# Completion counting for the per-quarter plane reduction: one fold semaphore per product buffer and one semaphore per GpSimd add stage

A Trainium2 kernel in raw Bass, reviewed for correctness before it was run.

## The reference

~~~python
import numpy as np
import jax
import jax.numpy as jnp
def _softmax(x, axis=-1):
    return jax.nn.softmax(x, axis=axis)
def _gelu(x):
    return jax.nn.gelu(x, approximate=True)
def _silu(x):
    return jax.nn.silu(x)
def _sigmoid(x):
    return jax.nn.sigmoid(x)
def _layernorm(x, axis=-1, eps=1e-05):
    m = jnp.mean(x, axis=axis, keepdims=True)
    v = jnp.var(x, axis=axis, keepdims=True)
    return (x - m) / jnp.sqrt(v + eps)
def _scatter_add(tgt, idx, src, axis=0):
    return tgt.at[idx].add(src)
def _segment_sum(src, seg, n):
    return jax.ops.segment_sum(src, seg, n)
kernel_name = 'mk_conv_preact_d2_conv_nchw256_r4_2b1e96'
def setup_inputs(seed: int=0):
    np.random.seed(seed)
    _w = jnp.asarray
    def _rec_inputs():
        import jax
        import jax.numpy as jnp
        _gk = jax.random.key(seed)
        x = -0.0002091 + 1 * jax.random.normal(jax.random.fold_in(_gk, 1), (32, 64, 56, 56), jnp.float32)
        return x
    x = _rec_inputs()
    def _L0_conv_setup():
        import jax, jax.numpy as jnp
        import numpy as np
        from jax import lax
        EPS = 1e-05
        def _prelu(x, a):
            a = a[None, :, None, None]
            return jnp.where(x >= 0, x, a * x)
        def _bn(x, gamma, beta, mean, var):
            scale = (gamma / jnp.sqrt(var + EPS))[None, :, None, None]
            shift = (beta - gamma * mean / jnp.sqrt(var + EPS))[None, :, None, None]
            return x * scale + shift
        key = jax.random.key(seed)
        ks = jax.random.split(key, 13)
        B, C, H, W = (32, 64, 56, 56)
        O = 64
        return {'x': jax.random.normal(ks[0], (B, C, H, W), jnp.float32), 'dw_weight': jax.random.normal(ks[1], (C, 1, 3, 3), jnp.float32), 'prelu1_a': jax.random.uniform(ks[2], (C,), jnp.float32) * 0.25, 'bn1_gamma': jax.random.uniform(ks[3], (C,), jnp.float32) + 0.5, 'bn1_beta': jax.random.normal(ks[4], (C,), jnp.float32) * 0.1, 'bn1_mean': jax.random.normal(ks[5], (C,), jnp.float32) * 0.1, 'bn1_var': jax.random.uniform(ks[6], (C,), jnp.float32) + 0.5, 'pw_weight': jax.random.normal(ks[7], (O, C), jnp.float32), 'prelu2_a': jax.random.uniform(ks[8], (O,), jnp.float32) * 0.25, 'bn2_gamma': jax.random.uniform(ks[9], (O,), jnp.float32) + 0.5, 'bn2_beta': jax.random.normal(ks[10], (O,), jnp.float32) * 0.1, 'bn2_mean': jax.random.normal(ks[11], (O,), jnp.float32) * 0.1, 'bn2_var': jax.random.uniform(ks[12], (O,), jnp.float32) + 0.5}
    _L0_conv_all = _L0_conv_setup()
    _L0_conv_in = {k: v for k, v in _L0_conv_all.items() if k in ('dw_weight', 'prelu1_a', 'bn1_gamma', 'bn1_beta', 'bn1_mean', 'bn1_var', 'pw_weight', 'prelu2_a', 'bn2_gamma', 'bn2_beta', 'bn2_mean', 'bn2_var')}
    del _L0_conv_all
    def _L1_conv_setup():
        import jax, jax.numpy as jnp
        import numpy as np
        K = 3
        PAD = (K - 1) // 2
        def _extract_patches(x):
            B, C, H, Wd = x.shape
            xp = jnp.pad(x, ((0, 0), (0, 0), (PAD, PAD), (PAD, PAD)))
            patches = jnp.stack([xp[:, :, i:i + H, j:j + Wd] for i in range(K) for j in range(K)], axis=-1)
            return patches
        key = jax.random.key(seed)
        k1, k2, k3 = jax.random.split(key, 3)
        B, C, H, Wd = (4, 64, 32, 32)
        x = jax.random.normal(k1, (B, C, H, Wd), dtype=jnp.float32)
        W = jax.random.normal(k2, (C * K * K, C), dtype=jnp.float32) * (1.0 / np.sqrt(C))
        b = jax.random.normal(k3, (C * K * K,), dtype=jnp.float32) * 0.01
        return {'x': x, 'W': W, 'b': b}
    _L1_conv_all = _L1_conv_setup()
    _L1_conv_in = {k: v for k, v in _L1_conv_all.items() if k in ('W', 'b')}
    del _L1_conv_all
    return {'x': x, 'L0_conv_dw_weight': _L0_conv_in['dw_weight'], 'L0_conv_prelu1_a': _L0_conv_in['prelu1_a'], 'L0_conv_bn1_gamma': _L0_conv_in['bn1_gamma'], 'L0_conv_bn1_beta': _L0_conv_in['bn1_beta'], 'L0_conv_bn1_mean': _L0_conv_in['bn1_mean'], 'L0_conv_bn1_var': _L0_conv_in['bn1_var'], 'L0_conv_pw_weight': _L0_conv_in['pw_weight'], 'L0_conv_prelu2_a': _L0_conv_in['prelu2_a'], 'L0_conv_bn2_gamma': _L0_conv_in['bn2_gamma'], 'L0_conv_bn2_beta': _L0_conv_in['bn2_beta'], 'L0_conv_bn2_mean': _L0_conv_in['bn2_mean'], 'L0_conv_bn2_var': _L0_conv_in['bn2_var'], 'L1_conv_W': _L1_conv_in['W'], 'L1_conv_b': _L1_conv_in['b']}
def reference(x, L0_conv_dw_weight, L0_conv_prelu1_a, L0_conv_bn1_gamma, L0_conv_bn1_beta, L0_conv_bn1_mean, L0_conv_bn1_var, L0_conv_pw_weight, L0_conv_prelu2_a, L0_conv_bn2_gamma, L0_conv_bn2_beta, L0_conv_bn2_mean, L0_conv_bn2_var, L1_conv_W, L1_conv_b):
    import jax
    import jax.numpy as jnp
    def _L0_conv_ref(x, dw_weight, prelu1_a, bn1_gamma, bn1_beta, bn1_mean, bn1_var, pw_weight, prelu2_a, bn2_gamma, bn2_beta, bn2_mean, bn2_var):
        import jax, jax.numpy as jnp
        import numpy as np
        from jax import lax
        EPS = 1e-05
        def _prelu(x, a):
            a = a[None, :, None, None]
            return jnp.where(x >= 0, x, a * x)
        def _bn(x, gamma, beta, mean, var):
            scale = (gamma / jnp.sqrt(var + EPS))[None, :, None, None]
            shift = (beta - gamma * mean / jnp.sqrt(var + EPS))[None, :, None, None]
            return x * scale + shift
        C = x.shape[1]
        residual = x
        h = jnp.sign(x)
        h = jnp.sign(h)
        wd = jnp.sign(dw_weight)
        h = lax.conv_general_dilated(h, wd, window_strides=(1, 1), padding=((1, 1), (1, 1)), dimension_numbers=('NCHW', 'OIHW', 'NCHW'), feature_group_count=C)
        h = _prelu(h, prelu1_a)
        h = _bn(h, bn1_gamma, bn1_beta, bn1_mean, bn1_var)
        h = jnp.sign(h)
        wp = jnp.sign(pw_weight)
        h = jnp.einsum('bchw,oc->bohw', h, wp)
        h = _prelu(h, prelu2_a)
        h = _bn(h, bn2_gamma, bn2_beta, bn2_mean, bn2_var)
        return h + residual
    def _L1_conv_ref(x, W, b):
        import jax, jax.numpy as jnp
        import numpy as np
        K = 3
        PAD = (K - 1) // 2
        def _extract_patches(x):
            B, C, H, Wd = x.shape
            xp = jnp.pad(x, ((0, 0), (0, 0), (PAD, PAD), (PAD, PAD)))
            patches = jnp.stack([xp[:, :, i:i + H, j:j + Wd] for i in range(K) for j in range(K)], axis=-1)
            return patches
        B, C, H, Wd = x.shape
        filters = jnp.einsum('bchw,oc->bohw', x, W) + b[None, :, None, None]
        filters = filters.reshape(B, C, K * K, H, Wd).transpose(0, 1, 3, 4, 2)
        patches = _extract_patches(x)
        return jnp.sum(patches * filters, axis=-1)
    def _gn(v, G=32, eps=1e-05):
        B_, C_, H_, W_ = v.shape
        g = v.reshape(B_, G, C_ // G, H_, W_)
        m = jnp.mean(g, axis=(2, 3, 4), keepdims=True)
        s = jnp.var(g, axis=(2, 3, 4), keepdims=True)
        return ((g - m) / jnp.sqrt(s + eps)).reshape(v.shape)
    def _ln_c(v, eps=1e-06):
        m = jnp.mean(v, axis=1, keepdims=True)
        s = jnp.var(v, axis=1, keepdims=True)
        return (v - m) / jnp.sqrt(s + eps)
    def _ln_t(v, eps=1e-05):
        m = jnp.mean(v, axis=-1, keepdims=True)
        s = jnp.var(v, axis=-1, keepdims=True)
        return (v - m) / jnp.sqrt(s + eps)
    def _to_tokens(v):
        B_, C_, H_, W_ = v.shape
        return v.reshape(B_, C_, H_ * W_).transpose(0, 2, 1)
    def _from_tokens(t, like):
        B_, C_, H_, W_ = like.shape
        return t.transpose(0, 2, 1).reshape(B_, C_, H_, W_)
    x = x + _L0_conv_ref(_gn(x), L0_conv_dw_weight, L0_conv_prelu1_a, L0_conv_bn1_gamma, L0_conv_bn1_beta, L0_conv_bn1_mean, L0_conv_bn1_var, L0_conv_pw_weight, L0_conv_prelu2_a, L0_conv_bn2_gamma, L0_conv_bn2_beta, L0_conv_bn2_mean, L0_conv_bn2_var)
    x = x + _L1_conv_ref(_gn(x), L1_conv_W, L1_conv_b)
    return x
_drawn_inputs = setup_inputs
def setup_inputs(seed=0):
    import zlib
    import numpy as np
    out = dict(_drawn_inputs(seed))
    spreads = {}
    factors = {'L0_conv_bn2_beta': 3.037, 'L0_conv_bn2_mean': 3.323, 'L1_conv_b': 8.0}
    for name, (base, spread) in spreads.items():
        noise = np.random.default_rng([zlib.crc32(name.encode()), seed]).standard_normal(out[name].shape)
        drawn = base * np.exp(spread * noise) if base else spread * noise
        out[name] = jnp.asarray(drawn.astype(out[name].dtype))
    for name, factor in factors.items():
        out[name] = (out[name] * factor).astype(out[name].dtype)
    return out
~~~

## The kernel before

This version failed with a semaphore race:

~~~text
SemaphoreRace: Pool (I-438) waits for semaphore $161 folded >= 16, which can be met by Pool (I-428) (incremented it to 16) and also by Pool (I-436) (incremented it to 32): on hardware the wait may pass after either.
~~~

~~~python
from contextlib import ExitStack
import concourse.bass as bass
from concourse import mybir
F32 = mybir.dt.float32
BF16 = mybir.dt.bfloat16
FP16 = mybir.dt.float16
U32 = mybir.dt.uint32
ALU = mybir.AluOpType
ACT = mybir.ActivationFunctionType
AX = mybir.AxisListType
P = 128
RING = 4
EPS = 1e-5
def preact_involution_kernel(nc, x, dw, a1, gam1, bet1, mu1, var1, pw, a2, gam2, bet2, mu2, var2, W, b, out):
    B, C, H, WD = x.shape
    KK = 9
    NPIX = H * WD
    TILES = B * C // P
    ROWS = 7
    CH = ROWS * WD
    CHUNKS = H // ROWS
    QUARTERS = CHUNKS // 2
    QP = 2 * CH
    QR = 2 * ROWS
    HP, WP = H + 2, WD + 2
    UNITS = QUARTERS * KK
    SLOTS = 3
    ADDS = 4
    BUFS = 3
    PLANES = 8
    PAIR_K = KK - 1
    N_GROUP = 2 * NPIX
    assert P == 2 * C and TILES % RING == 0 and UNITS % SLOTS == 0 and CH <= 512
    x_t = x.rearrange("(n s) c h w -> n (s c) (h w)", s=2)
    out_t = out.rearrange("(n s) c h w -> n (s c) (h w)", s=2)
    with ExitStack() as ctx:
        def sb(name, shape, dt):
            return ctx.enter_context(nc.sbuf_tensor(name, shape, dt))
        def sem(name):
            return ctx.enter_context(nc.semaphore(name))
        xb = sb("xb", [P, RING, NPIX], F32)
        signs = sb("signs", [P, HP, WP], BF16)
        q = sb("q", [P, 2, HP, WP], F32)
        mirror = sb("mirror", [P, 2, QUARTERS, ROWS, WP], F32)
        unused = sb("unused", [P, NPIX], BF16)
        ab = sb("ab", [P, 2, 2, CH], BF16)
        prod = sb("prod", [P, BUFS, PLANES, QP], F32)
        ob = sb("ob", [P, 2, QP], F32)
        st = sb("st", [P, RING, 28], F32)
        ident = sb("ident", [P, P], FP16)
        ident_bf = sb("ident_bf", [P, P], BF16)
        pw_k = sb("pw_k", [P, P], BF16)
        dw_diag = sb("dw_diag", [P, KK, P], BF16)
        pw_block = sb("pw_block", [P, P], BF16)
        pw_a = sb("pw_a", [P, P], BF16)
        pw_b = sb("pw_b", [P, P], BF16)
        ident_sg = sb("ident_sg", [P, P], BF16)
        pw_a_sg = sb("pw_a_sg", [P, P], BF16)
        pw_b_sg = sb("pw_b_sg", [P, P], BF16)
        ident_f32 = sb("ident_f32", [P, P], F32)
        w_t = sb("w_t", [P, KK, C], F32)
        bias = sb("bias", [P, KK], F32)
        col = sb("col", [P, 30], F32)
        minus_half = sb("minus_half", [P, 2], F32)
        minus_k_terms = sb("minus_k_terms", [P, 1], BF16)
        dws = sb("dws", [P, KK], F32)
        RAW = KK * C + C + 2 * KK + 10
        raw = prod[:, 0, 0, 0:RAW]
        LARGE = KK * C + KK
        w_raw, b_raw = raw[:, 0:KK * C], raw[:, KK * C:LARGE]
        pw_raw, dw_raw = raw[:, LARGE:LARGE + C], raw[:, LARGE + C:LARGE + C + KK]
        prm = raw[:, RAW - 10:RAW]
        tap_ps = ctx.enter_context(nc.psum_tensor("tap_ps", [P, SLOTS, 2, 512], F32))
        dw_ps = ctx.enter_context(nc.psum_tensor("dw_ps", [P, 512], F32))
        pw_ps = ctx.enter_context(nc.psum_tensor("pw_ps", [P, 512], F32))
        A1, GAM1, BET1, MU1, VAR1, A2, GAM2, BET2, MU2, VAR2 = range(10)
        (RS1, RS2,
         S1, SA, T1, S2, T2,
         SG, NTAU, A_SC, B_SC, A_BI, B_BI,
         HALF_T0, NEG_HALF_T0, KEEP_A, KEEP_B, STEP_A, STEP_B, W_A, W_B,
         TMP, VE1, VE2,
         SGD, NEG_D, S2_SG, NEG_K, NEG_DK, Z_BI) = range(30)
        SUM0, SH0, NM0, SQ0, SHV0, VAR0, RP0, R0, ZS, ZB, INVZ, RATIO, NEG_ZS, HALF_B = range(14)
        SUM1, SH1, NM1, SQ1, SHV1, VARIANCE1, RP1, QS, QB, B4, INV1, QS_ZS, MEAN1, CEN1 = range(14, 28)
        sums = sb("sums", [P, 2, CHUNKS], F32)
        scaled = sb("scaled", [P, CHUNKS], F32)
        def c_(n):
            return col[:, n:n + 1]
        def two(n):
            return col[:, n:n + 2]
        def p_(n):
            return prm[:, n:n + 1]
        params_in, bn2_in, weights_in = sem("params_in"), sem("bn2_in"), sem("weights_in")
        w_in, w_both_in = sem("w_in"), sem("w_both_in")
        ident_ready, pads_ready, half_ready = sem("ident_ready"), sem("pads_ready"), sem("half_ready")
        pool_set, dve_set, act_set = sem("pool_set"), sem("dve_set"), sem("act_set")
        var_eps_ready, rs_ready, signs_ready = sem("var_eps_ready"), sem("rs_ready"), sem("signs_ready")
        bias_ready, w_turned, pw_turned, k_ready, pwk_ready = sem("bias_ready"), sem("w_turned"), sem("pw_turned"), sem("k_ready"), sem("pwk_ready")
        consts_ready, w_copied = sem("consts_ready"), sem("w_copied")
        x_loaded = [sem(f"x_loaded{i}") for i in range(RING)]
        sum0_done, nm0_done, sq0_done, var0_done, r0_done = sem("sum0_done"), sem("nm0_done"), sem("sq0_done"), sem("var0_done"), sem("r0_done")
        signs_done, inv_z_done, ratio_done = sem("signs_done"), sem("inv_z_done"), sem("ratio_done")
        sum1_done, nm1_done, sq1_done, var1_done, r1_done = sem("sum1_done"), sem("nm1_done"), sem("sq1_done"), sem("var1_done"), sem("r1_done")
        shuffled = [sem(f"shuffled_{name}") for name in ("mean0", "var0", "mean1", "var1")]
        pow0_done, pow1_done, r0_step, r1_step = sem("pow0_done"), sem("pow1_done"), sem("r0_step"), sem("r1_step")
        last_summed = sem("last_summed")
        q_done, inverse_done, b4_done = sem("q_done"), sem("inverse_done"), sem("b4_done")
        mirrored = [sem("mirrored0"), sem("mirrored1")]
        dw_ready, ab_done, pw_ready, relu_done, h_ready, x1_done = (
            sem("dw_ready"), sem("ab_done"), sem("pw_ready"), sem("relu_done"), sem("h_ready"), sem("x1_done"))
        taps_ready, prod_done, added = sem("taps_ready"), sem("prod_done"), sem("added")
        folded, paired = sem("folded"), sem("paired")
        stored = [sem("stored0"), sem("stored1")]
        def wait(eng, s, value):
            if value > 0:
                eng.wait_ge(s, value)
        class Tile:
            def __init__(self, n):
                self.n, self.slot, self.par = n, n % RING, n % 2
                self.first, self.last = n == 0, n == TILES - 1
            def count(self, per, plus=0):
                return self.n * per + plus
            def rounds(self, per=16):
                return (self.n // RING + 1) * per
        def program(step):
            for i in range(-3, TILES + 1):
                step(*(Tile(i + d) if 0 <= i + d < TILES else None for d in range(-1, 4)))
        def quarter(t, qq):
            return t.n * QUARTERS + qq
        def planes(g):
            return [prod[:, g % BUFS, n, :] for n in range(PLANES)]
        def due(u, delay, first, every, count, now, later):
            for piece in range(count):
                at = first + every * piece + delay
                tile = now if at < UNITS else later
                if tile and at % UNITS == u:
                    yield tile, piece
        def chunks_due(u, delay, mid, front):
            return due(u, delay, FIRST_CHUNK, CHUNK_EVERY, CHUNKS, front, mid)
        def quarters_due(u, delay, done, taps):
            return due(u, delay, 0, KK, QUARTERS, taps, done)
        def rows3(ap):
            return ap.rearrange("p (a b) -> p a b", b=WD)
        block = ctx.enter_context(nc.Block())
        @block.sync
        def _(sp):
            for n, v in enumerate((a1, gam1, bet1, mu1, var1)):
                sp.dma_start(prm[0:C, n:n + 1], v.rearrange("(c a) -> c a", a=1)).then_inc(params_in, 16)
            sp.dma_start(pw_raw[0:C, :], pw).then_inc(params_in, 16)
            sp.dma_start(dw_raw[0:C, :], dw.rearrange("c a i j -> c (a i j)")).then_inc(params_in, 16)
            sp.dma_start(xb[:, 0, :], x_t[0]).then_inc(x_loaded[0], 16)
            sp.dma_start(w_raw[0:C, :].rearrange("c (k i) -> c k i", k=KK), W.rearrange("(c k) i -> c k i", k=KK)).then_inc(w_in, 16)
            sp.dma_start(b_raw[0:C, :], b.rearrange("(c k) -> c k", k=KK)).then_inc(w_in, 16)
            sp.wait_ge(params_in, 16 * 7)
            sp.wait_ge(bn2_in, 16 * 5)
            sp.dma_start(raw[C:P, LARGE:RAW], raw[0:C, LARGE:RAW]).then_inc(weights_in, 16)
            sp.wait_ge(w_in, 16 * 2)
            sp.dma_start(raw[C:P, 0:LARGE], raw[0:C, 0:LARGE]).then_inc(w_both_in, 16)
            def store(t, qq):
                if t.last and qq == QUARTERS - 1:
                    sp.wait_ge(last_summed, 4)
                else:
                    wait(sp, added, ADDS * (quarter(t, qq) + 1))
                sp.dma_start(out_t[t.n, :, qq * QP:(qq + 1) * QP],
                             ob[:, qq % 2, :]).then_inc(stored[qq % 2], 16)
            def mirror_half(t, half):
                wait(sp, q_done, t.count(2, half + 1))
                for side in range(2):
                    own, other = slice(side * C, side * C + C), slice(P - C - side * C, P - side * C)
                    for qq in range(half * 2, half * 2 + 2):
                        first = (2 * qq + side) * ROWS + 1
                        sp.dma_start(mirror[own, t.par, qq, :, :], q[other, t.par, first:first + ROWS, :]).then_inc(mirrored[half], 16)
            def step(done, taps, mid, front, load):
                if load and not load.first:
                    wait(sp, q_done, load.count(2, -6))
                    sp.dma_start(xb[:, load.slot, :],
                                 x_t[load.n]).then_inc(x_loaded[load.slot], 16)
                for u in range(UNITS):
                    for t, qq in quarters_due(u, OUT_DELAY + 1, done, taps):
                        store(t, qq)
                    for half in range(2):
                        if mid and u == Q_AT[half] + 1:
                            if half == 0:
                                wait(sp, taps_ready, mid.count(UNITS, -UNITS))
                            mirror_half(mid, half)
            program(step)
            for s in stored:
                sp.wait_ge(s, 16 * 2 * TILES)
        @block.gpsimd
        def _(pool):
            pool.memset(minus_half[:], -0.5).then_inc(pool_set, 1)
            pool.memset(ident[:], 0.0).then_inc(pool_set, 1)
            for n, v in enumerate((a2, gam2, bet2, mu2, var2)):
                pool.dma_start(prm[0:C, 5 + n:6 + n], v.rearrange("(c a) -> c a", a=1)).then_inc(bn2_in, 16)
            pool.memset(pw_block[:], 0.0).then_inc(half_ready, 1)
            pool.wait_ge(pool_set, 2)
            pool.affine_select(out=ident[:], in_=ident[:], compare_op=ALU.not_equal, fill=1.0, base=0,
                               pattern=[[-1, P]], channel_multiplier=1).then_inc(ident_ready, 1)
            pool.wait_ge(var_eps_ready, 1)
            pool.tensor_tensor(col[:, RS1:RS2 + 1], col[:, VE1:VE2 + 1], minus_half[:], ALU.pow).then_inc(rs_ready, 1)
            pool.wait_ge(consts_ready, 1)
            def s_(t, n):
                return st[:, t.slot, n:n + 1]
            def rstd(t, shuf, own, other, var, var_done, power, pow_done):
                wait(pool, shuf, t.count(1, 1))
                pool.tensor_scalar(s_(t, var), s_(t, own), s_(t, other), EPS * N_GROUP, ALU.add, ALU.add).then_inc(var_done, 1)
                wait(pool, var_done, t.count(1, 1))
                pool.tensor_tensor(s_(t, power), s_(t, var), minus_half[:, 0:1], ALU.pow).then_inc(pow_done, 1)
            def rstd0(t):
                rstd(t, shuffled[1], SQ0, SHV0, VAR0, var0_done, RP0, pow0_done)
            def rstd1(t):
                rstd(t, shuffled[3], SQ1, SHV1, VARIANCE1, var1_done, RP1, pow1_done)
            def add(dst, a, c):
                return pool.tensor_tensor(dst, a, c, ALU.add).then_inc(added, 1)
            def fold(t, qq):
                g = quarter(t, qq)
                wait(pool, prod_done, KK * g + 6)
                pool.dma_start(prod[:, g % BUFS, 3:6, :], prod[:, g % BUFS, 0:3, :], accum_op=ALU.add,
                               max_dma_last_dim=6 * QP).then_inc(folded, 16)
            def add67(t, qq):
                g = quarter(t, qq)
                pr = planes(g)
                pool.wait_ge(paired, g + 1)
                add(pr[6], pr[6], pr[7])
            def add45(t, qq):
                g = quarter(t, qq)
                pr = planes(g)
                pool.wait_ge(folded, 16 * (g + 1))
                add(pr[4], pr[4], pr[5])
            def add36(t, qq):
                g = quarter(t, qq)
                pr = planes(g)
                pool.wait_ge(added, ADDS * g + 1)
                add(pr[3], pr[3], pr[6])
            def final(t, qq):
                g = quarter(t, qq)
                pr = planes(g)
                wait(pool, stored[qq % 2], t.count(16 * 2, 16 * (qq // 2)))
                pool.wait_ge(added, ADDS * g + 3)
                add(ob[:, qq % 2, :], pr[3], pr[4])
            def step(done, taps, mid, front, load):
                for u in range(UNITS):
                    for what, delay in ((fold, FOLD_DELAY), (add67, ADD67_DELAY), (add45, ADD45_DELAY), (add36, ADD36_DELAY),
                                        (final, OUT_DELAY)):
                        for t, qq in quarters_due(u, delay, done, taps):
                            if not (t.last and qq == QUARTERS - 1):
                                what(t, qq)
                    if front and u == R0_AT:
                        rstd0(front)
                    if mid and u == R1_AT:
                        rstd1(mid)
            program(step)
        @block.tensor
        def _(pe):
            pe.wait_ge(ident_ready, 1)
            pe.wait_ge(signs_ready, 3)
            pe.matmul(dw_ps[:, 0:P], pw_block[:], ident_bf[:], start=True, stop=True)
            pe.matmul(dw_ps[:, P:2 * P], pw_block[:], ident_sg[:], start=True, stop=True).then_inc(pw_turned, 1)
            pe.wait_ge(pwk_ready, 1)
            pe.matmul(pw_ps[:, 0:1], pw_k[:], minus_k_terms[:], start=True, stop=True).then_inc(k_ready, 1)
            pe.wait_ge(consts_ready, 1)
            def turn_w():
                pe.wait_ge(bias_ready, 1)
                for k in range(KK):
                    for side in range(2):
                        own = slice(side * C, side * C + C)
                        last = pe.matmul(tap_ps[own, 0, k // 8, (k % 8) * C:(k % 8) * C + C], w_raw[own, k * C:k * C + C],
                                         ident_f32[own, own], start=True, stop=True)
                last.then_inc(w_turned, 1)
            def unit(t, u):
                qq, k = divmod(u, KK)
                before = t.count(UNITS, u - SLOTS)
                if before % KK == PAIR_K:
                    wait(pe, paired, before // KK + 1)
                else:
                    wait(pe, prod_done, before + 1)
                for half in range(2):
                    if u == half * UNITS // 2:
                        pe.wait_ge(mirrored[half], t.count(64, 64))
                for out_side in range(2):
                    for side in range(2):
                        own, to = slice(side * C, side * C + C), slice(out_side * C, out_side * C + C)
                        first = (2 * qq + side) * ROWS + 1
                        moving = q[own, t.par, first:first + ROWS, 1:1 + WD] if side == out_side else mirror[own, t.par, qq, :, 1:1 + WD]
                        mm = pe.matmul(rows3(tap_ps[to, u % SLOTS, side, 0:CH]), w_t[own, k, :], moving, start=True, stop=True)
                mm.then_inc(taps_ready, 1)
            def depthwise(t, c, taps):
                if c == 0 and taps.start == 0:
                    pe.wait_ge(signs_done, t.count(1, 1))
                if taps.start == 0:
                    wait(pe, ab_done, t.count(CHUNKS, c))
                for k in taps:
                    dy, dx = divmod(k, 3)
                    for side in range(2):
                        own = slice(side * C, side * C + C)
                        mm = pe.matmul(rows3(dw_ps[own, 0:CH]), dw_diag[own, k, own],
                                       signs[own, c * ROWS + dy:c * ROWS + dy + ROWS, dx:dx + WD],
                                       start=(k == 0), stop=(k == KK - 1))
                if taps.stop == KK:
                    mm.then_inc(dw_ready, 1)
            def pointwise(t, c):
                pe.wait_ge(ab_done, t.count(CHUNKS, c + 1))
                wait(pe, x1_done, t.count(CHUNKS, c))
                for n, pw_n in enumerate((pw_a, pw_b)):
                    for side in range(2):
                        own = slice(side * C, side * C + C)
                        mm = pe.matmul(pw_ps[own, 0:CH], pw_n[own, own], ab[own, c % 2, n, :], start=(n == 0), stop=(n == 1))
                mm.then_inc(pw_ready, 1)
            def add_h(t, c):
                pe.wait_ge(relu_done, t.count(CHUNKS, c + 1))
                for n, pw_n in enumerate((pw_a_sg, pw_b_sg)):
                    for side in range(2):
                        own = slice(side * C, side * C + C)
                        mm = pe.matmul(pw_ps[own, 0:CH], pw_n[own, own], ab[own, c % 2, n, :], start=False, stop=(n == 1),
                                       skip_group_check=True)
                mm.then_inc(h_ready, 1)
            def step(done, taps, mid, front, load):
                for u in range(UNITS):
                    if mid and mid.first and u == TURN_AT:
                        turn_w()
                    if taps and taps.first and u == 0:
                        pe.wait_ge(w_copied, 1)
                    if taps:
                        unit(taps, u)
                    for t, c in chunks_due(u, 0, mid, front):
                        depthwise(t, c, range(0, 5))
                    for t, c in chunks_due(u, 1, mid, front):
                        depthwise(t, c, range(5, KK))
                    for t, c in chunks_due(u, PW_DELAY, mid, front):
                        pointwise(t, c)
                    for t, c in chunks_due(u, ADD_H_DELAY, mid, front):
                        add_h(t, c)
            program(step)
        @block.scalar
        def _(act):
            def acts(o, i, f, **kw):
                return nc.scalar.activation(o, i, f, **kw)
            act.wait_ge(weights_in, 16)
            act.wait_ge(half_ready, 1)
            acts(dws[:], dw_raw, ACT.Sign).then_inc(act_set, 1)
            acts(pw_block[0:C, 0:C], pw_raw[0:C, :], ACT.Sign)
            acts(pw_block[C:P, C:P], pw_raw[C:P, :], ACT.Sign).then_inc(signs_ready, 1)
            def s_(t, n):
                return st[:, t.slot, n:n + 1]
            def conv_act(t, c):
                act.wait_ge(dw_ready, t.count(CHUNKS, c + 1))
                wait(act, h_ready, t.count(CHUNKS, c - 1))
                acts(ab[:, c % 2, 0, :], dw_ps[:, 0:CH], ACT.Sign, scale=c_(A_SC), bias=c_(A_BI))
                acts(ab[:, c % 2, 1, :], dw_ps[:, 0:CH], ACT.Sign, scale=c_(B_SC), bias=c_(B_BI)).then_inc(ab_done, 1)
            def relu_act(t, c):
                act.wait_ge(pw_ready, t.count(CHUNKS, c + 1))
                acts(pw_ps[:, 0:CH], pw_ps[:, 0:CH], ACT.Relu, scale=c_(NEG_D), bias=c_(NEG_DK)).then_inc(relu_done, 1)
            def sum0(t):
                act.wait_ge(x_loaded[t.slot], t.rounds())
                wait(act, sq1_done, t.count(1, -1))
                acts(unused[:], xb[:, t.slot, :], ACT.Copy, scale=-1.0 / N_GROUP, accum_out=s_(t, SUM0)).then_inc(sum0_done, 1)
            def square0(t):
                act.wait_ge(shuffled[0], t.count(1, 1))
                acts(s_(t, NM0), s_(t, SUM0), ACT.Identity, bias=s_(t, SH0)).then_inc(nm0_done, 1)
                act.wait_ge(nm0_done, t.count(1, 1))
                acts(unused[:], xb[:, t.slot, :], ACT.Square, bias=s_(t, NM0), accum_out=s_(t, SQ0)).then_inc(sq0_done, 1)
            def sum1(t):
                act.wait_ge(x1_done, t.count(CHUNKS, CHUNKS))
                wait(act, sum1_done, t.count(1, 0))
                acts(scaled[:], sums[:, t.par, :], ACT.Identity, scale=s_(t, NEG_ZS), bias=s_(t, HALF_B),
                     accum_out=s_(t, SUM1)).then_inc(sum1_done, 1)
            def square1(t, front):
                act.wait_ge(shuffled[2], t.count(1, 1))
                acts(s_(t, NM1), s_(t, SUM1), ACT.Identity, bias=s_(t, SH1)).then_inc(nm1_done, 1)
                act.wait_ge(nm1_done, t.count(2, 1))
                acts(s_(t, CEN1), s_(t, ZB), ACT.Identity, bias=s_(t, NM1)).then_inc(nm1_done, 1)
                act.wait_ge(nm1_done, t.count(2, 2))
                if front:
                    act.wait_ge(sq0_done, front.count(1, 1))
                else:
                    wait(act, sq1_done, t.count(1, 0))
                acts(unused[:], xb[:, t.slot, :], ACT.Square, scale=s_(t, ZS), bias=s_(t, CEN1), accum_out=s_(t, SQ1)).then_inc(sq1_done, 1)
            def sign0(t):
                wait(act, dw_ready, t.count(CHUNKS))
                acts(signs[:, 1:1 + H, 1:1 + WD], rows3(xb[:, t.slot, :]), ACT.Sign, bias=s_(t, NM0)).then_inc(signs_done, 1)
            def scales0(t):
                act.wait_ge(pow0_done, t.count(1, 1))
                acts(s_(t, R0), s_(t, RP0), ACT.Copy, scale=float(N_GROUP) ** 0.5)
                acts(s_(t, ZS), s_(t, RP0), ACT.Copy, scale=float(N_GROUP) ** 0.5, bias=1.0).then_inc(r0_step, 1)
                act.wait_ge(r0_step, t.count(1, 1))
                acts(s_(t, ZB), s_(t, NM0), ACT.Identity, scale=s_(t, R0), bias=c_(Z_BI))
                acts(s_(t, NEG_ZS), s_(t, ZS), ACT.Copy, scale=-1.0 / N_GROUP).then_inc(r0_done, 1)
                act.wait_ge(r0_done, t.count(1, 1))
                acts(s_(t, HALF_B), s_(t, ZB), ACT.Copy, scale=-0.5 / CHUNKS)
            def q_pass(t):
                if t.first:
                    act.wait_ge(bias_ready, 1)
                act.wait_ge(pow1_done, t.count(1, 1))
                acts(s_(t, QS), s_(t, RP1), ACT.Copy, scale=float(N_GROUP) ** 0.5).then_inc(r1_step, 1)
                acts(s_(t, MEAN1), s_(t, NM1), ACT.Copy, scale=-1.0)
                act.wait_ge(r1_step, t.count(1, 1))
                acts(s_(t, QS_ZS), s_(t, QS), ACT.Copy, scale=s_(t, ZS))
                acts(s_(t, QB), s_(t, CEN1), ACT.Copy, scale=s_(t, QS)).then_inc(r1_done, 1)
                act.wait_ge(r1_done, t.count(1, 1))
                wait(act, prod_done, t.count(UNITS, -UNITS))
            def q_half(t, half):
                a, z = half * H // 2, (half + 1) * H // 2
                acts(q[:, t.par, 1 + a:1 + z, 1:1 + WD], rows3(xb[:, t.slot, :])[:, a:z, :], ACT.Identity,
                     scale=s_(t, QS_ZS), bias=s_(t, QB)).then_inc(q_done, 1)
            def centre_bias(t):
                act.wait_ge(inverse_done, t.count(1, 1))
                acts(s_(t, B4), s_(t, INV1), ACT.Identity, bias=bias[:, 4:5]).then_inc(b4_done, 1)
            sum0(Tile(0))
            square0(Tile(0))
            act.wait_ge(pads_ready, 2)
            sign0(Tile(0))
            act.wait_ge(consts_ready, 1)
            def step(done, taps, mid, front, load):
                for u in range(UNITS):
                    for t, c in chunks_due(u, AB_DELAY, mid, front):
                        conv_act(t, c)
                    for t, c in chunks_due(u, PW_DELAY, mid, front):
                        relu_act(t, c)
                    if front:
                        for at, what in ((SUM0_AT, sum0), (SQUARE0_AT, square0), (SIGN0_AT, sign0), (SCALES0_AT, scales0)):
                            if u == at and not (front.first and what is not scales0):
                                what(front)
                    if mid and u == SUM1_AT:
                        sum1(mid)
                    if mid and u == B4_AT + 1:
                        centre_bias(mid)
                    if mid and u == SQUARE1_AT:
                        square1(mid, front)
                    if mid and u == Q_AT[0]:
                        q_pass(mid)
                    for half in range(2):
                        if mid and u == Q_AT[half]:
                            q_half(mid, half)
            program(step)
        @block.vector
        def _(dve):
            v = nc.vector
            steps = [0]
            def then(ins):
                steps[0] += 1
                ins.then_inc(dve_set, 1)
                dve.wait_ge(dve_set, steps[0])
            def s_(t, n):
                return st[:, t.slot, n:n + 1]
            PAIR = [i ^ 1 for i in range(32)]
            def shuffle(t, ready, own, other, shuf):
                wait(dve, ready, t.count(1, 1))
                v.stream_shuffle(s_(t, other), s_(t, own), PAIR).then_inc(shuf, 1)
            def mean0(t):
                shuffle(t, sum0_done, SUM0, SH0, shuffled[0])
            def var0(t):
                shuffle(t, sq0_done, SQ0, SHV0, shuffled[1])
            def mean1(t):
                shuffle(t, sum1_done, SUM1, SH1, shuffled[2])
            def var1(t):
                shuffle(t, sq1_done, SQ1, SHV1, shuffled[3])
            v.memset(signs[:], 0.0).then_inc(pads_ready, 1)
            v.memset(q[:], 0.0).then_inc(pads_ready, 1)
            dve.wait_ge(weights_in, 16)
            v.tensor_scalar(c_(VE1), p_(VAR1), EPS, None, ALU.add)
            v.tensor_scalar(c_(VE2), p_(VAR2), EPS, None, ALU.add).then_inc(var_eps_ready, 1)
            dve.wait_ge(ident_ready, 1)
            then(v.tensor_scalar(c_(SGD), p_(A2), 1.0, -2.0, ALU.is_gt, ALU.mult))
            then(v.tensor_scalar(c_(SGD), c_(SGD), 1.0, None, ALU.add))
            v.tensor_scalar(ident_sg[:], ident[:], c_(SGD), None, ALU.mult).then_inc(signs_ready, 1)
            v.tensor_copy(ident_bf[:], ident[:]).then_inc(signs_ready, 1)
            dve.wait_ge(act_set, 1)
            for k in range(KK):
                v.tensor_scalar(dw_diag[:, k, :], ident[:], dws[:, k:k + 1], None, ALU.mult)
            dve.wait_ge(rs_ready, 1)
            for g, be, mu, rs, s, t in ((GAM1, BET1, MU1, RS1, S1, T1), (GAM2, BET2, MU2, RS2, S2, T2)):
                then(v.tensor_tensor(c_(s), p_(g), c_(rs), ALU.mult))
                then(v.tensor_tensor(c_(TMP), c_(s), p_(mu), ALU.mult))
                then(v.tensor_tensor(c_(t), p_(be), c_(TMP), ALU.subtract))
            then(v.tensor_tensor(c_(SA), c_(S1), p_(A1), ALU.mult))
            mean0(Tile(0))
            then(v.tensor_scalar(c_(SG), c_(S1), 0.0, 2.0, ALU.is_ge, ALU.mult))
            then(v.tensor_scalar(c_(SG), c_(SG), -1.0, None, ALU.add))
            then(v.tensor_scalar(c_(NTAU), c_(SA), 0.0, -2.0, ALU.is_ge, ALU.mult))
            then(v.tensor_scalar(c_(NTAU), c_(NTAU), 1.0, None, ALU.add))
            then(v.tensor_tensor(two(A_SC), two(S1), two(SG), ALU.mult))
            then(v.tensor_scalar(two(A_BI), two(SG), c_(T1), None, ALU.mult))
            then(v.tensor_scalar(c_(HALF_T0), c_(T1), 0.0, 0.5, ALU.is_equal, ALU.mult))
            v.tensor_scalar(c_(NEG_HALF_T0), c_(HALF_T0), -1.0, None, ALU.mult)
            v.tensor_scalar(two(KEEP_A), two(A_BI), 0.0, None, ALU.is_le)
            v.tensor_scalar(c_(TMP), c_(HALF_T0), -1.0, 1.0, ALU.mult, ALU.add)
            then(v.tensor_scalar(two(STEP_A), two(A_SC), 0.0, c_(HALF_T0), ALU.not_equal, ALU.mult))
            v.tensor_scalar(two(W_A), two(SG), c_(TMP), None, ALU.mult)
            v.scalar_tensor_tensor(c_(A_BI), c_(A_SC), c_(NEG_HALF_T0), c_(A_BI), ALU.mult, ALU.add)
            then(v.scalar_tensor_tensor(c_(B_BI), c_(B_SC), c_(HALF_T0), c_(B_BI), ALU.mult, ALU.add))
            v.tensor_tensor(two(A_SC), two(A_SC), two(KEEP_A), ALU.mult)
            v.tensor_tensor(two(STEP_A), two(STEP_A), two(SG), ALU.mult)
            then(v.tensor_scalar(c_(NEG_K), c_(T1), 0.0, None, ALU.is_gt))
            then(v.scalar_tensor_tensor(c_(NEG_K), c_(T1), 0.0, c_(NEG_K), ALU.is_lt, ALU.subtract))
            then(v.tensor_tensor(c_(NEG_K), c_(NEG_K), c_(STEP_A), ALU.add))
            then(v.tensor_tensor(minus_k_terms[:], c_(NEG_K), c_(STEP_B), ALU.add))
            then(v.tensor_scalar(c_(NEG_D), p_(A2), -1.0, None, ALU.add))
            then(v.tensor_tensor(c_(NEG_D), c_(NEG_D), c_(SGD), ALU.mult))
            v.tensor_tensor(c_(S2_SG), c_(S2), c_(SGD), ALU.mult)
            dve.wait_ge(pw_turned, 1)
            v.tensor_copy(pw_k[:], dw_ps[:, 0:P]).then_inc(pwk_ready, 1)
            v.tensor_scalar(pw_a[:], dw_ps[:, 0:P], c_(W_A), None, ALU.mult)
            v.tensor_scalar(pw_b[:], dw_ps[:, 0:P], c_(W_B), None, ALU.mult)
            v.tensor_scalar(pw_a_sg[:], dw_ps[:, P:2 * P], c_(W_A), None, ALU.mult)
            v.tensor_scalar(pw_b_sg[:], dw_ps[:, P:2 * P], c_(W_B), None, ALU.mult)
            dve.wait_ge(k_ready, 1)
            then(v.tensor_copy(c_(NEG_K), pw_ps[:, 0:1]))
            v.tensor_tensor(c_(NEG_DK), c_(NEG_D), c_(NEG_K), ALU.mult)
            then(v.tensor_tensor(c_(TMP), c_(NEG_K), c_(S2), ALU.mult))
            v.tensor_tensor(c_(Z_BI), c_(T2), c_(TMP), ALU.add).then_inc(consts_ready, 1)
            dve.wait_ge(consts_ready, 1)
            dve.wait_ge(pads_ready, 2)
            var0(Tile(0))
            dve.wait_ge(w_both_in, 16)
            v.tensor_copy(ident_f32[:], ident[:])
            v.tensor_copy(bias[:], b_raw).then_inc(bias_ready, 1)
            def copy_w():
                dve.wait_ge(w_turned, 1)
                v.tensor_copy(w_t[:, 0:8, :].rearrange("p k c -> p (k c)"), tap_ps[:, 0, 0, :])
                v.tensor_copy(w_t[:, 8, :], tap_ps[:, 0, 1, 0:C]).then_inc(w_copied, 1)
            def inv_z(t):
                dve.wait_ge(r0_step, t.count(1, 1))
                v.reciprocal(s_(t, INVZ), s_(t, ZS)).then_inc(inv_z_done, 1)
            def ratio(t):
                dve.wait_ge(inv_z_done, t.count(1, 1))
                v.tensor_tensor(s_(t, RATIO), s_(t, INVZ), c_(S2_SG), ALU.mult).then_inc(ratio_done, 1)
            def x1_sum(t, c):
                if c == 0:
                    dve.wait_ge(ratio_done, t.count(1, 1))
                dve.wait_ge(h_ready, t.count(CHUNKS, c + 1))
                xc = xb[:, t.slot, c * CH:(c + 1) * CH]
                v.scalar_tensor_tensor(xc, pw_ps[:, 0:CH], s_(t, RATIO), xc, ALU.mult, ALU.add,
                                       accum_out=sums[:, t.par, c:c + 1]).then_inc(x1_done, 1)
            def centre_bias(t):
                wait(dve, r1_step, t.count(1, 1))
                v.reciprocal(s_(t, INV1), s_(t, QS)).then_inc(inverse_done, 1)
            def product(t, u):
                qq, k = divmod(u, KK)
                dy, dx = divmod(k, 3)
                if u == 0:
                    dve.wait_ge(q_done, t.count(2, 2))
                if u == 4:
                    dve.wait_ge(b4_done, t.count(1, 1))
                g = quarter(t, qq)
                if k == 0:
                    wait(dve, folded, 16 * (g - BUFS + 1))
                if k == 3:
                    wait(dve, added, ADDS * (g - BUFS + 1))
                dve.wait_ge(taps_ready, t.count(UNITS, u + 1))
                r = qq * QR + dy
                psum = tap_ps[:, u % SLOTS, :, 0:CH]
                place = psum if k == PAIR_K else prod[:, g % BUFS, k, :].rearrange("p (j n) -> p j n", j=2)
                v.scalar_tensor_tensor(
                    place.rearrange("p j (a b) -> p j a b", b=WD),
                    psum.rearrange("p j (a b) -> p j a b", b=WD),
                    s_(t, B4) if k == 4 else bias[:, k:k + 1],
                    q[:, t.par, r:r + QR, dx:dx + WD].rearrange("p (j a) b -> p j a b", j=2),
                    ALU.add, ALU.mult).then_inc(prod_done, 1)
            def pair(t, qq):
                g = quarter(t, qq)
                dve.wait_ge(prod_done, KK * (g + 1))
                into = prod[:, g % BUFS, PLANES - 1, :].rearrange("p (j n) -> p j n", j=2)
                v.scalar_tensor_tensor(into, tap_ps[:, (KK * g + PAIR_K) % SLOTS, :, 0:CH], s_(t, MEAN1), into,
                                       ALU.add, ALU.add).then_inc(paired, 1)
            def last_quarter(t):
                ob_n, g = (QUARTERS - 1) % 2, quarter(t, QUARTERS - 1)
                pr = prod[:, g % BUFS, :, :]
                dve.wait_ge(paired, g + 1)
                v.tensor_tensor(pr[:, 0:3, :], pr[:, 0:3, :], pr[:, 3:6, :], ALU.add).then_inc(last_summed, 1)
                dve.wait_ge(last_summed, 1)
                v.tensor_tensor(pr[:, 0:2, :], pr[:, 0:2, :], pr[:, 6:8, :], ALU.add).then_inc(last_summed, 1)
                dve.wait_ge(last_summed, 2)
                v.tensor_tensor(pr[:, 0, :], pr[:, 0, :], pr[:, 1, :], ALU.add).then_inc(last_summed, 1)
                dve.wait_ge(last_summed, 3)
                dve.wait_ge(stored[ob_n], t.count(16 * 2, 16))
                v.tensor_tensor(ob[:, ob_n, :], pr[:, 2, :], pr[:, 0, :], ALU.add).then_inc(last_summed, 1)
            def step(done, taps, mid, front, load):
                for u in range(UNITS):
                    if mid and mid.first and u == TURN_AT + 2:
                        copy_w()
                    for t, c in chunks_due(u, X1_DELAY, mid, front):
                        x1_sum(t, c)
                    if taps:
                        product(taps, u)
                    for t, qq in quarters_due(u, KK, done, taps):
                        pair(t, qq)
                    for at, who, what in ((MEAN0_AT, front, mean0), (VAR0_AT, front, var0), (MEAN1_AT, mid, mean1),
                                          (VAR1_AT, mid, var1), (B4_AT, mid, centre_bias),
                                          (INV_Z_AT, front, inv_z), (RATIO_AT, front, ratio)):
                        if u == at and who and not (who.first and what in (mean0, var0)):
                            what(who)
            program(step)
            last_quarter(Tile(TILES - 1))
FIRST_CHUNK = 13
CHUNK_EVERY = 4
PW_DELAY = 6
AB_DELAY = 2
X1_DELAY = 9
ADD_H_DELAY = 8
TURN_AT = 27
SUM0_AT = 1
MEAN0_AT = 1
SQUARE0_AT = 5
VAR0_AT = 7
R0_AT = 9
SIGN0_AT = 9
SCALES0_AT = 14
INV_Z_AT = 19
RATIO_AT = 20
SUM1_AT = 18
MEAN1_AT = 15
SQUARE1_AT = 18
VAR1_AT = 21
R1_AT = 23
Q_AT = (23, 26)
B4_AT = 29
FOLD_DELAY = 6
ADD67_DELAY = 11
ADD45_DELAY = 18
ADD36_DELAY = 20
OUT_DELAY = 22
_INS = ["x", "L0_conv_dw_weight", "L0_conv_prelu1_a", "L0_conv_bn1_gamma", "L0_conv_bn1_beta", "L0_conv_bn1_mean",
        "L0_conv_bn1_var", "L0_conv_pw_weight", "L0_conv_prelu2_a", "L0_conv_bn2_gamma", "L0_conv_bn2_beta",
        "L0_conv_bn2_mean", "L0_conv_bn2_var", "L1_conv_W", "L1_conv_b"]
def kernel(**inputs):
    import numpy as _np
    import concourse.bacc as _bacc
    from concourse import mybir as _mybir
    from concourse.bass_utils import run_bass_kernel_spmd as _run
    nc = _bacc.Bacc("TRN2", target_bir_lowering=False, num_devices=1)
    arrays, args = {}, []
    for name in _INS:
        a = _np.ascontiguousarray(inputs[name])
        arrays[f"in_{name}_dram"] = a
        args.append(nc.dram_tensor(f"in_{name}_dram", a.shape, _mybir.dt.from_np(a.dtype), kind="ExternalInput").ap())
    shape = inputs["x"].shape
    args.append(nc.dram_tensor("out_0_dram", shape, _mybir.dt.from_np(_np.dtype("float32")), kind="ExternalOutput").ap())
    preact_involution_kernel(nc, *args)
    r = _run(nc, [arrays], core_ids=[0])
    return r.results[0]["out_0_dram"]
~~~

## The change

The eight planes of each quarter but the last are reduced by one accumulating DMA, which folds planes 0 to 2 onto 3 to 5, and by four GpSimd adds. The change gives each of the three product buffers its own fold semaphore, so that a wait names exactly one DMA even while the folds of several quarters are in flight. The shared `added` count is replaced by `summed67`, `summed45`, `summed36` and `summed`, so each consumer of an add waits for that add's own semaphore. The arithmetic and the schedule stay as they were.

~~~diff
--- before.py
+++ after.py
@@ -24,13 +24,12 @@
     QR = 2 * ROWS
     HP, WP = H + 2, WD + 2
     UNITS = QUARTERS * KK
     SLOTS = 3
-    ADDS = 4
+    N_GROUP = 2 * NPIX
     BUFS = 3
     PLANES = 8
     PAIR_K = KK - 1
-    N_GROUP = 2 * NPIX
     assert P == 2 * C and TILES % RING == 0 and UNITS % SLOTS == 0 and CH <= 512
     x_t = x.rearrange("(n s) c h w -> n (s c) (h w)", s=2)
     out_t = out.rearrange("(n s) c h w -> n (s c) (h w)", s=2)
     with ExitStack() as ctx:
@@ -107,10 +106,11 @@
         q_done, inverse_done, b4_done = sem("q_done"), sem("inverse_done"), sem("b4_done")
         mirrored = [sem("mirrored0"), sem("mirrored1")]
         dw_ready, ab_done, pw_ready, relu_done, h_ready, x1_done = (
             sem("dw_ready"), sem("ab_done"), sem("pw_ready"), sem("relu_done"), sem("h_ready"), sem("x1_done"))
-        taps_ready, prod_done, added = sem("taps_ready"), sem("prod_done"), sem("added")
-        folded, paired = sem("folded"), sem("paired")
+        taps_ready, prod_done = sem("taps_ready"), sem("prod_done")
+        summed67, summed45, summed36, summed = sem("summed67"), sem("summed45"), sem("summed36"), sem("summed")
+        folded, paired = [sem(f"folded{i}") for i in range(BUFS)], sem("paired")
         stored = [sem("stored0"), sem("stored1")]
         def wait(eng, s, value):
             if value > 0:
                 eng.wait_ge(s, value)
@@ -159,9 +159,9 @@
             def store(t, qq):
                 if t.last and qq == QUARTERS - 1:
                     sp.wait_ge(last_summed, 4)
                 else:
-                    wait(sp, added, ADDS * (quarter(t, qq) + 1))
+                    sp.wait_ge(summed, quarter(t, qq) + 1)
                 sp.dma_start(out_t[t.n, :, qq * QP:(qq + 1) * QP],
                              ob[:, qq % 2, :]).then_inc(stored[qq % 2], 16)
             def mirror_half(t, half):
                 wait(sp, q_done, t.count(2, half + 1))
@@ -209,36 +209,35 @@
             def rstd0(t):
                 rstd(t, shuffled[1], SQ0, SHV0, VAR0, var0_done, RP0, pow0_done)
             def rstd1(t):
                 rstd(t, shuffled[3], SQ1, SHV1, VARIANCE1, var1_done, RP1, pow1_done)
-            def add(dst, a, c):
-                return pool.tensor_tensor(dst, a, c, ALU.add).then_inc(added, 1)
             def fold(t, qq):
                 g = quarter(t, qq)
                 wait(pool, prod_done, KK * g + 6)
                 pool.dma_start(prod[:, g % BUFS, 3:6, :], prod[:, g % BUFS, 0:3, :], accum_op=ALU.add,
-                               max_dma_last_dim=6 * QP).then_inc(folded, 16)
+                               max_dma_last_dim=6 * QP).then_inc(folded[g % BUFS], 16)
             def add67(t, qq):
                 g = quarter(t, qq)
                 pr = planes(g)
                 pool.wait_ge(paired, g + 1)
-                add(pr[6], pr[6], pr[7])
+                pool.tensor_tensor(pr[6], pr[6], pr[7], ALU.add).then_inc(summed67, 1)
             def add45(t, qq):
                 g = quarter(t, qq)
                 pr = planes(g)
-                pool.wait_ge(folded, 16 * (g + 1))
-                add(pr[4], pr[4], pr[5])
+                pool.wait_ge(folded[g % BUFS], 16 * (g // BUFS + 1))
+                pool.tensor_tensor(pr[4], pr[4], pr[5], ALU.add).then_inc(summed45, 1)
             def add36(t, qq):
                 g = quarter(t, qq)
                 pr = planes(g)
-                pool.wait_ge(added, ADDS * g + 1)
-                add(pr[3], pr[3], pr[6])
+                pool.wait_ge(summed67, g + 1)
+                pool.tensor_tensor(pr[3], pr[3], pr[6], ALU.add).then_inc(summed36, 1)
             def final(t, qq):
                 g = quarter(t, qq)
                 pr = planes(g)
                 wait(pool, stored[qq % 2], t.count(16 * 2, 16 * (qq // 2)))
-                pool.wait_ge(added, ADDS * g + 3)
-                add(ob[:, qq % 2, :], pr[3], pr[4])
+                pool.wait_ge(summed45, g + 1)
+                pool.wait_ge(summed36, g + 1)
+                pool.tensor_tensor(ob[:, qq % 2, :], pr[3], pr[4], ALU.add).then_inc(summed, 1)
             def step(done, taps, mid, front, load):
                 for u in range(UNITS):
                     for what, delay in ((fold, FOLD_DELAY), (add67, ADD67_DELAY), (add45, ADD45_DELAY), (add36, ADD36_DELAY),
                                         (final, OUT_DELAY)):
@@ -542,11 +541,11 @@
                 if u == 4:
                     dve.wait_ge(b4_done, t.count(1, 1))
                 g = quarter(t, qq)
                 if k == 0:
-                    wait(dve, folded, 16 * (g - BUFS + 1))
+                    wait(dve, folded[g % BUFS], 16 * (g // BUFS))
                 if k == 3:
-                    wait(dve, added, ADDS * (g - BUFS + 1))
+                    wait(dve, summed, g - BUFS + 1)
                 dve.wait_ge(taps_ready, t.count(UNITS, u + 1))
                 r = qq * QR + dy
                 psum = tap_ps[:, u % SLOTS, :, 0:CH]
                 place = psum if k == PAIR_K else prod[:, g % BUFS, k, :].rearrange("p (j n) -> p j n", j=2)
~~~

## The check

The check is the build for the chip, then a run in the instruction-level simulator with its race detector on. The run must end, and the outputs must be finite and agree with the reference within bounds. The ways it can end:

A. it passes
B. a data race: two accesses to the same memory (SBUF, PSUM or DRAM) that nothing orders, a PSUM bank conflict among them
C. a semaphore race: a wait that different increments can meet, or an increment or clear that is not ordered with a wait and can change what the wait sees
D. deadlock or hang: instructions wait on each other for ever, whether the build finds the cycle, the simulator stops, or the run times out
E. NaN or inf turns up in an output or on the way
F. wrong values: finite, but they differ from the reference by more than the check allows
G. a read of memory that was never written or still holds another tile's data, or an access out of bounds
H. the build refuses the kernel: no space, an operand or instruction that the hardware rules do not allow, or a check of the builder such as low-precision accumulation
I. the chip stops the program with an error

## The review, before the run

Sizes: TILES = 16, UNITS = 36, four quarters per tile, so g runs from 0 to 63. Positions below are in units, counted from the start of quarter g at 9g.

**Fold semaphores (the reported fault).** Fold g is issued at 9g+6 and increments `folded[g % BUFS]`. The next fold on that semaphore is g+3, at 9g+33. Between them, at 9g+18, the same GpSimd stream runs `pool.wait_ge(folded[g % BUFS], 16 * (g // BUFS + 1))`. Fold g has therefore landed before fold g+3 is issued, and at most one DMA is in flight per semaphore. This is the one-semaphore-per-slot rule of the Trainium skill's DMA page.

The Vector wait `16 * (g // BUFS)` names fold g-3. Fold g cannot run ahead of it, because `wait(pool, prod_done, KK * g + 6)` needs products that follow that wait. At g = 3 the value is 16. At g = 63 it is 336, and folds 0, 3, …, 60 make 21 increments of 16. Fold 63 is skipped and nothing waits for it.

**Add order.** At position 20 the loop issues `add67(g+1)` before `add36(g)`. A single count with `ADDS * g + 3` would have let `final` pass before `add36(g)`. With four semaphores, `add36` waits `summed67 >= g+1`, and `final` waits for both `summed45` and `summed36` at g+1. Each is incremented once per quarter, in order, by GpSimd alone. `add36` also needs the folded plane 3, and the stream has already passed `add45(g)`'s fold wait at 9g+18.

**Reuse of `prod`.**
- The products in planes 0–2 are read only by the fold, except in the last quarter, and k = 0 waits for fold g-3.
- Planes 3–7 are guarded at k = 3 by `summed >= g - BUFS + 1`, which is final g-3. That final implies `add45`, `add36` and, through it, `add67`.
- At g = 63 the value is 61, and 63 finals exist.
- The fold writes planes 3–5 while Vector writes 6 and 7, so there is no overlap.

**`ob`.** `store` waits `summed >= g+1`. `final` waits for the previous store of the same parity before it writes. The last quarter waits `stored[1] >= 496` on Vector, and SP waits `last_summed` 4.

**Other DMA counts past the first tile.** `mirrored[half]` takes 64 per tile, so the next tile's copies must not start before TensorE's wait. `q_pass(t+1)` needs `pow1_done`, hence `var1` at unit 21. On Vector that follows `product(t, 21)`, hence unit 21 on TensorE, after both mirrored waits (units 0 and 18). This holds for the last tile, where `front` is None. `x_loaded` is per slot and guarded by `q_done`.

**Deadlock.**
- Product k = 3 of quarter g sits at 9g+3 and needs final g-3 at 9g-5. That needs store g-5 (SP at 9g-22) and pairs up to g-2 (Vector at 9g-9).
- `add67(g+1)` at 9g+20 needs `pair(g+1)` at 9g+18, which needs fold g-1 at 9g-3 and final g-2 at 9g+4.
- `mean1` at Vector unit 15 waits for `sum1` at ScalarE unit 18. ScalarE needs TensorE only to unit 14, and TensorE needs products up to 11.
- No wait closes a cycle.

**PSUM.** Unit 9g+11 waits for `paired` and the others for `prod_done`, so the slot holding the in-place k = 8 product is not overwritten. This code is unchanged.

**Numerics.** The fold gives 3+0, 4+1, 5+2. The adds give 6+7, 4+5, 3+6 and 3+4, so all eight planes are counted once. `pair` puts tap 8 and the mean into plane 7, and `B4` restores the centred residual. The last quarter sums the same planes on Vector.

**Names and space.** No use of `ADDS`, `added` or `add(` remains. `N_GROUP` still follows `NPIX`. Five more semaphores fit, and SBUF is unchanged.

**Least trust:** the steady state after the first quarter, since the earlier run stopped there. The specific line is the accumulating DMA with `max_dma_last_dim=6 * QP`, though it is unchanged but for its semaphore and already built.

Chances: A 0.85, B 0.04, C 0.04, D 0.02, E 0.005, F 0.03, G 0.005, H 0.005, I 0.005.

Forecast: A

## The result

The version passed the check. It also gave the right result on a Trainium2 chip.

## Why

**The reported race.** The earlier tool message names a GpSimd wait for `folded >= 16` that two increments could meet, one to 16 and one to 32. Only `add45` of quarter 0 waits on GpSimd for that value, so the increments are those of folds 0 and 1. In units from the start of quarter 0, fold 0 is issued at 6, fold 1 at 15, and the wait stands at 18. Both DMAs could therefore be in flight on one semaphore.

The new version uses `.then_inc(folded[g % BUFS], 16)`. The nearest folds that share fold g's semaphore are g-3 and g+3. Fold g+3 is issued at 9g+33, and `pool.wait_ge(folded[g % BUFS], 16 * (g // BUFS + 1))` stands earlier in the same stream, at 9g+18. So one fold at most is in flight per semaphore.

A second order gives the same result. Fold g+3 waits for six products of its quarter. The one with k = 3 waits for `summed`, that is, for final g.

**The Vector side.** `wait(dve, folded[g % BUFS], 16 * (g // BUFS))` asks for fold g-3. Fold g cannot add to the count early, because `wait(pool, prod_done, KK * g + 6)` needs products behind that Vector wait. For g below 3 the value is 0, and the helper skips it.

Writing `g // BUFS + 1` here would hang at quarter 0 (not run). In Vector's code the wait stands before product k = 0. On GpSimd, fold 0 stands behind a wait for six products. Vector would wait for fold 0, and fold 0 for Vector.

**The adds.** GpSimd's order at the start is `add67(0)` at 11, `add45(0)` at 18, `add67(1)` and then `add36(0)` at 20, and `final(0)` at 22. On the old shared count these are increments 1 to 5. The old final waited for 3, which `add67(1)` supplies before `add36(0)` is done. The old store waited for 4, which `add36(0)` supplies before `final(0)` has written `ob`.

The old Vector wait at k = 3 asked for `ADDS * (g - BUFS + 1)`, which is 4 at g = 3, so that count too is reached before `final(0)` has read planes 3 and 4. These faults are found by counting. The earlier run stopped at the fold semaphore and did not show them. With four semaphores, `final` waits for `summed45` and `summed36`, each at g+1, and the store waits for `summed` at g+1.

**Reuse of buffers.** Product k = 3 waits for `summed` at g-2, which is final g-3. Behind that final lie all the GpSimd reads of planes 3 to 7. At g = 63 the value is 61, and 63 finals exist. `ob` has one store in flight per parity, because `final` waits for the earlier one. The last quarter waits for 496 on `stored[1]`.

**Numbers.** The fold sums 0 into 3, 1 into 4 and 2 into 5. The adds then take 6+7, 4+5, 3+6 and 3+4. Each plane enters once, and the pass bears this out.

**Not settled.** The fold split and the add split came together. No run shows the new fold semaphores with the old `added` count. Nor does any run show how much of the allowed error is used, or how far the delays could move before a wait fails.

## On a chip

One run in the simulator shows one timing of the DMA engines; the Trainium skill's page "DMA: Bandwidth & Descriptors" says that up to 16 engines finish independently and that two DMAs in flight on one semaphore can fill each other's count. Here the version also gave the right result on a Trainium2 chip, which agrees with the ordering but is evidence of that result only, not of every timing.

## The review in hindsight

The forecast was right. The deciding step was the position count: fold g at 9g+6, the next fold on its semaphore "at 9g+33", and the `add45` wait between them at 9g+18. The check that `add67(g+1)` comes before `add36(g)` at position 20 showed that the second half of the change was needed too.

There is a real gap. The review says the old count "would have let `final` pass before `add36(g)`" and stops there. The same count shows that the old store wait, `ADDS * (quarter(t, qq) + 1)`, was met one add early as well, and so was the old Vector wait at k = 3, so their replacement by `summed` mattered for `ob` and for planes 3 and 4. This did not touch the forecast.

The closing choice of least trust, "the steady state after the first quarter", was broad, and the specific line it named, the accumulating DMA, was unchanged but for its semaphore. The narrower claim, that no fold on a semaphore is issued before the previous one has been waited for, the review had already worked out in its first paragraph.

## What to carry to other kernels

When DMAs of several pipeline stages can be in flight together, give each in-flight slot its own semaphore, and check in the issuing stream that the wait for one DMA stands before the issue of the next on that slot. When one count covers several stages, write out the increments in the order in which the schedule issues them, the next item's early stage included, before trusting "items times stages plus n". A tool message may name just one of several faults, so recount the neighbouring semaphores of the same schedule in the same repair.
